# A change to a kernel

A Trainium2 kernel in raw Bass. Each change is traced through the code before it is run; then its result is given, and at the end why.

## The inputs

From the reference program:

~~~python
kernel_name = 'mk_seq_preln_d1_jaxref_r8_4b14d4'
_drawn_inputs = setup_inputs
def setup_inputs(seed: int=0):
    np.random.seed(seed)
    _w = jnp.asarray
    def _L0_attn_setup():
        import jax, jax.numpy as jnp
        import numpy as np
        HEADS = 16
        def _fm(t):
            return jax.nn.elu(t) + 1.0
        key = jax.random.key(seed)
        ks = jax.random.split(key, 9)
        B, N, D = (4, 1024, 128)
        s = 1.0 / np.sqrt(D)
        return {'x': jax.random.normal(ks[0], (B, N, D), dtype=jnp.float32), 'wq': jax.random.normal(ks[1], (D, D), dtype=jnp.float32) * s, 'bq': jnp.zeros((D,), dtype=jnp.float32), 'wk': jax.random.normal(ks[2], (D, D), dtype=jnp.float32) * s, 'bk': jnp.zeros((D,), dtype=jnp.float32), 'wv': jax.random.normal(ks[3], (D, D), dtype=jnp.float32) * s, 'bv': jnp.zeros((D,), dtype=jnp.float32), 'wo': jax.random.normal(ks[4], (D, D), dtype=jnp.float32) * s, 'bo': jnp.zeros((D,), dtype=jnp.float32)}
    _L0_attn_in = _L0_attn_setup()
    def _L0_ffn_setup():
        import jax, jax.numpy as jnp
        import numpy as np
        B, S, D, E, F = (2, 256, 128, 8, 512)
        key = jax.random.key(seed)
        ks = jax.random.split(key, 4)
        return {'hidden_states': jax.random.normal(ks[0], (B, S, D), dtype=jnp.float32), 'Wr': jax.random.normal(ks[1], (D, E), dtype=jnp.float32) * (1.0 / np.sqrt(D)), 'W1': jax.random.normal(ks[2], (E, D, F), dtype=jnp.float32) * (1.0 / np.sqrt(D)), 'b1': jnp.zeros((E, F), dtype=jnp.float32), 'W2': jax.random.normal(ks[3], (E, F, D), dtype=jnp.float32) * (1.0 / np.sqrt(F)), 'b2': jnp.zeros((E, D), dtype=jnp.float32)}
    _L0_ffn_in = _L0_ffn_setup()
    _d = {'L0_attn_x': _L0_attn_in['x'], 'L0_attn_wq': _L0_attn_in['wq'], 'L0_attn_bq': _L0_attn_in['bq'], 'L0_attn_wk': _L0_attn_in['wk'], 'L0_attn_bk': _L0_attn_in['bk'], 'L0_attn_wv': _L0_attn_in['wv'], 'L0_attn_bv': _L0_attn_in['bv'], 'L0_attn_wo': _L0_attn_in['wo'], 'L0_attn_bo': _L0_attn_in['bo'], 'L0_ffn_Wr': _L0_ffn_in['Wr'], 'L0_ffn_W1': _L0_ffn_in['W1'], 'L0_ffn_b1': _L0_ffn_in['b1'], 'L0_ffn_W2': _L0_ffn_in['W2'], 'L0_ffn_b2': _L0_ffn_in['b2']}
    _x0 = _d['L0_attn_x']
    _d['L0_attn_x'] = jax.random.normal(jax.random.fold_in(jax.random.key(seed), 1), (4, 512, 128), dtype=_x0.dtype)
    del _x0
    return _d
def setup_inputs(seed=0):
    import zlib
    import numpy as np
    out = dict(_drawn_inputs(seed))
    spreads = {'L0_attn_bq': (0.0, 2.0),
     'L0_attn_bk': (0.0, 2.0),
     'L0_attn_bv': (0.0, 0.1),
     'L0_attn_bo': (0.0, 0.1),
     'L0_ffn_b1': (0.0, 0.314),
     'L0_ffn_b2': (0.0, 0.1)}
    factors = {}
    for name, (base, spread) in spreads.items():
        noise = np.random.default_rng([zlib.crc32(name.encode()), seed]).standard_normal(out[name].shape)
        drawn = base * np.exp(spread * noise) if base else spread * noise
        out[name] = jnp.asarray(drawn.astype(out[name].dtype))
    for name, factor in factors.items():
        out[name] = (out[name] * factor).astype(out[name].dtype)
    return out
~~~

## The kernel

This version passes the check below. Parts that the changes do not touch are left out, as marked.

~~~python
from contextlib import ExitStack
import concourse.bass as bass
from concourse import mybir
F32 = mybir.dt.float32
F16 = mybir.dt.float16
BF16 = mybir.dt.bfloat16
I32 = mybir.dt.int32
U32 = mybir.dt.uint32
ALU = mybir.AluOpType
ACT = mybir.ActivationFunctionType
AX_X = mybir.AxisListType.X
P = 128
# ... lines 13 to 20 left out
def preln_linear_attention_moe(nc, x, wq, bq, wk, bk, wv, bv, wo, bo, Wr, W1, b1, W2, b2, out):
    B, N, D = x.shape
    E, _, F = W1.shape
    assert D == P and N % P == 0 and F % P == 0
    J = N // P
    T = B * J
    TOK = B * N
    HD = D // HEADS
# ... lines 29 to 34 stand in the diff
    REGION = TOK + P
    NV = D + 1
# ... lines 37 to 43 stand in the diff
        def ps(name, shape, dt=F32):
            return ctx.enter_context(nc.psum_tensor(name, shape, dt))
        def sem(name):
            return ctx.enter_context(nc.semaphore(name))
        rows_dram = nc.dram_tensor("routed_rows", [(E + 1) * REGION, ROW], F32, kind="Internal").ap()
        x_sb = sb("x_sb", [P, T, D])
        wq_sb = sb("wq_sb", [P, D])
        wkv_sb = sb("wkv_sb", [P, 2 * D])
# ... lines 52 to 58 stand in the diff
        bias_in = sb("bias_in", [P, 4 * D])
        bias_b = sb("bias_b", [P, 4 * D])
        bias_hi = sb("bias_hi", [P, 4 * D], BF16)
# ... lines 62 to 66 left out
        ident = sb("ident", [P, P])
        head_mask = sb("head_mask", [P, D])
        head_sel = sb("head_sel", [P, HEADS])
        before = sb("before", [P, P], F16)
# ... lines 71 to 81 stand in the diff
        mv1 = sb("mv1", [P, T, 2])
        ve1 = sb("ve1", [P, T])
        nm1 = sb("nm1", [P, T])
        rs1 = sb("rs1", [P, T])
# ... lines 86 to 94 stand in the diff
        den = sb("den", [P, T, HEADS])
        zed = sb("zed", [P, T, HEADS])
        sc = sb("sc", [P, T, D])
        scT = sb("scT", [P, T, D])
        st2 = sb("st2", [P, T, 6])
        mv2 = sb("mv2", [P, T, 2])
        ve2 = sb("ve2", [P, T])
        nm2 = sb("nm2", [P, T])
        rs2 = sb("rs2", [P, T])
        rows = sb("rows", [P, T, ROW])
        hT = sb("hT", [P, T, D])
        lmax = sb("lmax", [P, T])
        lm = sb("lm", [P, T, E])
        pick = sb("pick", [P, T, E])
        first = sb("first", [P, T])
        onehot = sb("onehot", [P, T, E], F16)
        total = sb("total", [P, B, E], F16)
        ex = sb("ex", [P, T, E])
# ... lines 113 to 140 stand in the diff
        bank |= {2: pair23[:, 0], 3: pair23[:, 1], 5: pair56[:, 0], 6: pair56[:, 1]}
        xnT_ps = bank[0]
        att_ps = bank[1]
        q_ps = bank[1]
# ... lines 145 to 152 left out
        cnt_ps = bank[0]
        warm_ps = bank[2]
        tT_ps = [bank[0], bank[4]]
        hid_ps = [bank[2], bank[3]]
        y_ps = [bank[5], bank[6]]
        x_in = [sem(f"x_in{b}") for b in range(B)]
        wq_in, wkv_in, bias_in_s, wo_in, wr_in = sem("wq_in"), sem("wkv_in"), sem("bias_in_s"), sem("wo_in"), sem("wr_in")
        b1_in, b2_in, w1_in, w2_in = sem("b1_in"), sem("b2_in"), sem("w1_in"), sem("w2_in")
        pool_set, pool_const = sem("pool_set"), sem("pool_const")
        masks_s, xnv_s, dve_const, bias_ch, bias_done = sem("masks_s"), sem("xnv_s"), sem("dve_const"), sem("bias_ch"), sem("bias_done")
        st1_s, mv1_s, ve1_s, rs1_s, nmr1_s, xn_s = sem("st1_s"), sem("mv1_s"), sem("ve1_s"), sem("rs1_s"), sem("nmr1_s"), sem("xn_s")
        xnT_mm, xnT_s = sem("xnT_mm"), sem("xnT_s")
        q_mm, eq_s, q_s = sem("q_mm"), sem("eq_s"), sem("q_s")
        kv_mm, ek_s, k_s, v_s = sem("kv_mm"), sem("ek_s"), sem("k_s"), sem("v_s")
        ks_mm, kvd_s = sem("ks_mm"), sem("kvd_s")
        nd_mm, den_s, zed_s, sc_s = sem("nd_mm"), sem("den_s"), sem("zed_s"), sem("sc_s")
        scT_mm, scT_s = sem("scT_mm"), sem("scT_s")
        att_mm, x1_s = sem("att_mm"), sem("x1_s")
        st2_s, mv2_s, ve2_s, rs2_s, h_s = sem("st2_s"), sem("mv2_s"), sem("ve2_s"), sem("rs2_s"), sem("h_s")
        hT_mm, hT_s = sem("hT_mm"), sem("hT_s")
# ... lines 173 to 203 stand in the diff
            sp.dma_start(x_sb[:, tiles(1), :], x_v[1]).then_inc(x_in[1], 16)
            for i, bias in enumerate((bq, bk, bv, bo)):
                sp.dma_start(bias_in[:, i * D:(i + 1) * D], bias.partition_broadcast(P)).then_inc(bias_in_s, 16)
            for b in range(2, B):
                sp.dma_start(x_sb[:, tiles(b), :], x_v[b]).then_inc(x_in[b], 16)
            sp.dma_start(wo_sb[:], wo).then_inc(wo_in, 16)
            sp.dma_start(wr_sb[:], Wr).then_inc(wr_in, 16)
            sp.dma_start(b1_rows[:], b1.rearrange("e (c p) -> (e c) p", p=P)).then_inc(b1_in, 16)
# ... lines 212 to 256 stand in the diff
            def cleared(ins):
                n[0] += 1
                ins.then_inc(pool_set, 1)
                pool.wait_ge(pool_set, n[0])
            def select(t, pattern, cm, op, fill, base=0):
                return pool.affine_select(out=t, in_=t, compare_op=op, fill=fill, base=base, pattern=pattern,
                                          channel_multiplier=cm)
            cleared(pool.memset(ident[:], 0.0))
            select(ident[:], [[-1, P]], 1, ALU.not_equal, 1.0).then_inc(pool_const, 1)
            pool.memset(minus_half[:], -0.5).then_inc(pool_const, 1)
            cleared(pool.memset(part_mask[:], 1.0))
            select(part_mask[:], [[0, 1]], -1, ALU.is_ge, 0.0, base=2).then_inc(masks_s, 1)
            cleared(pool.memset(part_step[:], -1.0))
            select(part_step[:], [[-1, 2]], 1, ALU.is_ge, 0.0, base=-1).then_inc(masks_s, 1)
            def ln_scale(b, mv_s, mv, ve_s, ve, nm, rs_s, rs):
                pool.wait_ge(mv_s, J * (b + 1))
                pool.tensor_scalar(ve[:, tiles(b)], mv[:, tiles(b), 1], LN_EPS, None, ALU.add).then_inc(ve_s, 1)
                pool.tensor_scalar(nm[:, tiles(b)], mv[:, tiles(b), 0], -1.0, None, ALU.mult).then_inc(ve_s, 1)
# ... lines 275 to 277 left out
            def ln1(b):
                ln_scale(b, mv1_s, mv1, ve1_s, ve1, nm1, rs1_s, rs1)
                pool.tensor_tensor(nmr1[:, tiles(b)], nm1[:, tiles(b)], rs1[:, tiles(b)], ALU.mult).then_inc(nmr1_s, 1)
            def ln2(b):
# ... lines 282 to 284 left out
                    return
                ln_scale(b, mv2_s, mv2, ve2_s, ve2, nm2, rs2_s, rs2)
                for t in range(b * J, (b + 1) * J):
# ... lines 288 to 309 stand in the diff
            cleared(select(hm, [[-HD, HEADS], [0, HD]], 1, ALU.is_ge, 0.0))
            cleared(select(hm, [[HD, HEADS], [0, HD]], -1, ALU.is_ge, 0.0, base=HD - 1))
            cleared(pool.memset(head_sel[:], 1.0))
            cleared(select(head_sel[:], [[-HD, HEADS]], 1, ALU.is_ge, 0.0))
            select(head_sel[:], [[HD, HEADS]], -1, ALU.is_ge, 0.0, base=HD - 1).then_inc(pool_const, 1)
            ln1(1)
            cleared(pool.memset(before[:], 1.0))
            select(before[:], [[1, P]], -1, ALU.is_gt, 0.0).then_inc(pool_const, 1)
            pool.iota(region[:], pattern=[[0, J], [-1, E]], base=E, channel_multiplier=0,
                      allow_small_or_imprecise_dtypes=True).then_inc(pool_const, 1)
            ln1(2)
            ln1(3)
            pool.wait_ge(dve_const, 6)
            pool.iota(rows[:, :, D + NUMBER].bitcast(I32), pattern=[[N, B], [1, J]], base=0, channel_multiplier=J)\
# ... lines 324 to 336 stand in the diff
            ln2(1)
            scatter_rows(0)
            ln2(2)
# ... lines 340 to 343 left out
            for i in range(SLOT_TILES):
                scatter_output(i)
        @block.scalar
        def _(act):
# ... lines 348 to 350 left out
            act.preload_act_table(ACT.Exp)
            def normalise(b):
                act.wait_ge(x_in[b], 16)
                act.wait_ge(nmr1_s, b + 1)
                for t in range(b * J, (b + 1) * J - (VEC if b == 0 else 0)):
                    act.activation(xn[:, t, :], x_sb[:, t, :], ACT.Identity, bias=nmr1[:, t:t + 1],
                                   scale=rs1[:, t:t + 1]).then_inc(xn_s, 1)
            def copy_xnT(b):
                act.wait_ge(xnT_mm, b + 1)
# ... lines 360 to 372 stand in the diff
                act.copy(scT[:, tiles(b), :], scT_ps[:].rearrange("p (j d) -> p j d", j=J)).then_inc(scT_s, 1)
            def copy_hT(b):
                act.wait_ge(hT_mm, b + 1)
                act.copy(hT[:, tiles(b), :], hT_ps[:].rearrange("p (j d) -> p j d", j=J)).then_inc(hT_s, 1)
            def exp_logits(b):
                act.wait_ge(lm_s, b + 1)
                act.activation(ex[:, tiles(b), :], lm[:, tiles(b), :], ACT.Exp).then_inc(ex_s, 1)
# ... lines 380 to 394 left out
                if s == B:
                    exp_logits(s - 2)
            exp_logits(B - 1)
# ... lines 398 to 427 stand in the diff
            dve.memset(ones16[:], 1.0).then_inc(dve_const, 1)
            dve.memset(ones_e[:], 1.0).then_inc(dve_const, 1)
            dve.memset(v_sb[:, :, D:NV], 1.0).then_inc(dve_const, 1)
            dve.memset(rows[:, :, 2 * D:ROW], 0.0).then_inc(dve_const, 1)
            dve.memset(pad_rows[:], 0.0).then_inc(dve_const, 1)
# ... lines 433 to 441 left out
            def bias_parts():
                c = [0]
                def step(ins):
                    c[0] += 1
                    ins.then_inc(bias_ch, 1)
                    dve.wait_ge(bias_ch, c[0])
                dve.wait_ge(bias_in_s, 64)
                dve.wait_ge(masks_s, 2)
                dve.tensor_scalar(bias_b[:, 2 * D:], bias_in[:, 2 * D:], part_mask[:], None, ALU.mult)\
                    .then_inc(bias_ch, 1)
                c[0] += 1
                step(dve.tensor_scalar(bias_b[:, 0:2 * D], bias_in[:, 0:2 * D], 1.0, part_mask[:], ALU.add, ALU.mult))
                step(dve.tensor_copy(bias_hi[:], bias_b[:]))
                step(dve.scalar_tensor_tensor(out=bias_rest[:], in0=bias_hi[:], scalar=part_step[:, 0:1],
                                              in1=bias_b[:], op0=ALU.mult, op1=ALU.add))
                step(dve.tensor_copy(bias_mid[:], bias_rest[:]))
                dve.scalar_tensor_tensor(out=bias_rows[:], in0=bias_mid[:], scalar=part_step[:, 1:2],
# ... lines 459 to 472 stand in the diff
                if b == 0:
                    dve.wait_ge(pool_const, 3)
                dve.tensor_tensor(kvd[:, b, 0:D], ks_ps[:, 0:D], head_mask[:], ALU.mult).then_inc(kvd_s, 1)
                dve.tensor_scalar(kvd[:, b, D:ND], head_sel[:], ks_ps[:, D:NV], None, ALU.mult).then_inc(kvd_s, 1)
            def attend(b):
                dve.wait_ge(nd_mm, b + 1)
                dve.tensor_scalar(den[:, tiles(b), :], nd_ps[:, :, D:ND], DEN_EPS, None, ALU.add).then_inc(den_s, 1)
# ... lines 480 to 482 left out
                dve.tensor_tensor(sc[:, tiles(b), :].rearrange("p j (h e) -> p j h e", e=HD),
                                  nd_ps[:, :, 0:D].rearrange("p j (h e) -> p j h e", e=HD),
                                  zed[:, tiles(b), :].unsqueeze(3).broadcast_to([P, J, HEADS, HD]), ALU.mult)\
                    .then_inc(sc_s, 1)
            def residual(b):
                dve.wait_ge(att_mm, b + 1)
                dve.tensor_tensor(rows[:, tiles(b), D:2 * D], att_ps[:].rearrange("p (j d) -> p j d", j=J),
                                  x_sb[:, tiles(b), :], ALU.add).then_inc(x1_s, 1)
                dve.wait_ge(x1_s, b + 1)
                moments(b * J, rows[:, :, D:2 * D], st2_s, st2, mv2_s, mv2)
            def last_scales(b):
                dve.wait_ge(mv2_s, J * (b + 1))
                dve.tensor_scalar(ve2[:, tiles(b)], mv2[:, tiles(b), 1], LN_EPS, None, ALU.add).then_inc(ve2_s, 1)
                dve.tensor_scalar(nm2[:, tiles(b)], mv2[:, tiles(b), 0], -1.0, None, ALU.mult).then_inc(ve2_s, 1)
            def last_rows(b):
                dve.wait_ge(ve2_s, 2 * (b + 1))
                dve.wait_ge(rs2_s, b + 1)
                for t in range(b * J, (b + 1) * J):
                    dve.tensor_scalar(rows[:, t, 0:D], rows[:, t, D:2 * D], nm2[:, t:t + 1], rs2[:, t:t + 1],
                                      ALU.add, ALU.mult).then_inc(h_s, 1)
            def route(b):
                ts = tiles(b)
                lg = lg_ps.rearrange("p (j e) -> p j e", j=J)
                dve.wait_ge(lg_mm, b + 1)
                dve.tensor_reduce(lmax[:, ts], lg, AX_X, ALU.max).then_inc(lmax_s, 1)
# ... lines 508 to 511 left out
                if b == 0:
                    dve.wait_ge(pool_const, 5)
                dve.scalar_tensor_tensor(out=pick[:, ts, :], in0=lm[:, ts, :], scalar=0.0, in1=region[:],
                                         op0=ALU.is_equal, op1=ALU.mult).then_inc(pick_s, 1)
                dve.wait_ge(pick_s, b + 1)
                dve.tensor_reduce(first[:, ts], pick[:, ts, :], AX_X, ALU.max).then_inc(first_s, 1)
# ... lines 518 to 521 left out
                with nc.allow_low_precision(reason="counts up to the tiles of a batch"):
                    dve.tensor_reduce(total[:, b, :], onehot[:, ts, :].rearrange("p j e -> p e j"), AX_X, ALU.add)\
                        .then_inc(total_s, 1)
            def top_probability(b):
                dve.wait_ge(ex_s, b + 1)
                dve.tensor_reduce(exsum[:, tiles(b)], ex[:, tiles(b), :], AX_X, ALU.add).then_inc(exsum_s, 1)
                dve.wait_ge(exsum_s, b + 1)
                dve.reciprocal(rows[:, tiles(b), 2 * D], exsum[:, tiles(b)]).then_inc(prob_s, 1)
            def slots(b):
                ts = tiles(b)
                if b < B - 1:
                    dve.wait_ge(rk_mm, b + 1)
                dve.tensor_tensor(rk_m[:, ts, :], rk_ps.rearrange("p (j e) -> p j e", j=J),
                                  onehot[:, ts, :], ALU.mult).then_inc(rkm_s, 1)
# ... lines 536 to 543 stand in the diff
            for t in range(J - VEC, J):
                dve.tensor_scalar(xn[:, t, :], x_sb[:, t, :], rs1[:, t:t + 1], nmr1[:, t:t + 1], ALU.mult, ALU.add)\
                    .then_inc(xnv_s, 1)
# ... lines 547 to 573 left out
            top_probability(B - 1)
            c = [0]
            def step(ins):
# ... lines 577 to 658 stand in the diff
                if b == 0:
                    pe.wait_ge(pool_const, 1)
                else:
                    pe.wait_ge(xnT_s, b)
                for j in range(J):
# ... lines 664 to 669 left out
                    last = pe.transpose(xnT_ps[:, j * P:(j + 1) * P], xn[:, b * J + j, :], ident[:])
                last.then_inc(xnT_mm, 1)
            def product_ks(b):
# ... lines 673 to 678 left out
                for j in range(J):
                    t = b * J + j
                    last = pe.matmul(ks_ps[:, 0:NV], k_sb[:, t, :], v_sb[:, t, :], start=j == 0, stop=j == J - 1)
                last.then_inc(ks_mm, 1)
            def product_q(b):
# ... lines 684 to 693 left out
                pe.matmul(q_ps[:], bias_rows[:, 0:D], ones_bf[:], start=False, stop=True).then_inc(q_mm, 1)
            def product_kv(b):
# ... lines 696 to 700 left out
                for j in range(J):
                    dst = kv_ps[:, j, :]
                    pe.matmul(dst, xnT[:, b * J + j, :], wkv_sb[:], start=True, stop=False)
                    last = pe.matmul(dst, ones_bf[:, 0:P], bias_rows[:, D:3 * D], start=False, stop=True)
                    if j % 2:
                        last.then_inc(kv_mm, 1)
            def product_nd(b):
# ... lines 708 to 711 left out
                for j in range(J):
                    last = pe.matmul(nd_ps[:, j, 0:ND], qT[:, b, j * P:(j + 1) * P],
                                     kvd[:, b, :], start=True, stop=True)
                last.then_inc(nd_mm, 1)
            def scores_T(b):
# ... lines 717 to 719 left out
                for j in range(J):
                    last = pe.transpose(scT_ps[:, j * P:(j + 1) * P], sc[:, b * J + j, :], ident[:])
                last.then_inc(scT_mm, 1)
            def rows_T(b):
                pe.wait_ge(kvd_s, 2 * min(b + 2, B))
                for j in range(J):
                    pe.wait_ge(h_s, b * J + j + 1)
                    last = pe.transpose(hT_ps[:, j * P:(j + 1) * P], rows[:, b * J + j, 0:D], ident[:])
                last.then_inc(hT_mm, 1)
            def product_o(b):
# ... lines 730 to 733 left out
                for j in range(J):
                    dst = att_ps[:, j * D:(j + 1) * D]
                    pe.matmul(dst, scT[:, b * J + j, :], wo_sb[:], start=True, stop=False)
                    last = pe.matmul(dst, ones_bf[:, 0:P], bias_rows[:, 3 * D:4 * D], start=False, stop=True)
                last.then_inc(att_mm, 1)
            def logits(b):
# ... lines 740 to 745 left out
                for j in range(J):
                    last = pe.matmul(lg_ps[:, j * E:(j + 1) * E], hT[:, b * J + j, :], wr_sb[:], start=True, stop=True)
                last.then_inc(lg_mm, 1)
            def rank_sums(b):
                if b == 0:
                    pe.wait_ge(pool_const, 4)
                pe.wait_ge(onehot_s, b + 1)
                pe.wait_ge(xnT_s, B)
                if b >= 1:
                    pe.wait_ge(rkm_s, b)
# ... lines 756 to 762 left out
                for j in range(J - 1):
                    last = pe.matmul(rk[:, (j + 1) * E:].rearrange("p (j e) -> p j e", e=E), ones16[:],
                                     onehot[:, t0 + j:t0 + j + 1, :].broadcast_to([P, J - 1 - j, E]), start=False,
                                     stop=j == J - 2)
                if b < B - 1:
                    last.then_inc(rk_mm, 1)
                    return
                for a in range(B):
                    last = pe.matmul(cnt_ps[:, CNT:CNT + E], ones16[:], total[:, a, :], start=a == 0, stop=a == B - 1)
                last.then_inc(cnt_mm, 1)
# ... lines 773 to 811 left out
            pe.wait_ge(sc_s, B)
            pe.transpose(b1_ps[:, 0:E * FC], b1_rows[:], ident[0:E * FC, 0:E * FC]).then_inc(b1_mm, 1)
# ... lines 814 to 862 stand in the diff
    import numpy as _np
    import concourse.bacc as _bacc
# ... lines 865 to 873 left out
    args.append(nc.dram_tensor("out_0_dram", shape, _mybir.dt.float32, kind="ExternalOutput").ap())
# ... lines 875 to 877 left out
~~~

## The check

Each version is built for the chip and then run in the instruction-level simulator with its race detector on. The run must end, and the outputs must be finite and agree with the reference within bounds. A version can fail by a data race, a semaphore race, a deadlock, NaN or inf, wrong values, a read of memory that it has not written, or a refusal by the build. The simulator fills memory that was never written with NaN and refuses most reads of bytes that still belong to an earlier tile. The race detector takes semaphore waits and drains, with what follows from them, as order. Queue order serves between TensorE's matmuls and transposes, except in the row-tile case below; on another engine it does not order a compute instruction's write after an earlier compute instruction's read, whatever the distance. It also counts as data races, when nothing orders them, two engines on one PSUM bank and 32-partition quadrant, reads included; two matmuls from different row tiles of one tiling mode into one bank and quadrant; and two Pool instructions in which different Q7 cores both read or both write the same 16 partitions, the cores being counted from each operand's start partition. A wait on an engine's compute instruction covers its earlier compute instructions. Most reads of SBUF or PSUM bytes last written under another tensor's name are refused, padding included.

## Change 1, to the kernel above

~~~diff
--- before.py
+++ after.py
@@ -29,6 +29,8 @@
     FC = F // P
     SLOT_TILES = T + E - 1
     RING = 4
+    W1_RING = 3
+    SHIFT = 7
     PROB, NUMBER = D, D + 1
     TAIL = D + 4
     ROW = D + TAIL
@@ -37,7 +39,7 @@
     ND = D + HEADS
     CNT = J * E
     SKIP = 2 * TOK
-    FAR = (E + 1) * REGION
+    assert P == 1 << SHIFT
     with ExitStack() as ctx:
         def sb(name, shape, dt=F32):
             return ctx.enter_context(nc.sbuf_tensor(name, shape, dt))
@@ -52,7 +54,7 @@
         wo_sb = sb("wo_sb", [P, D])
         wr_sb = sb("wr_sb", [P, E])
         w1_sb = sb("w1_sb", [P, E, F])
-        w2_sb = sb("w2_sb", [P, E, FC, D])
+        w2_sb = [sb(f"w2_sb{c}", [P, E, D]) for c in range(FC)]
         b1_rows = sb("b1_rows", [E * FC, P])
         b1_sb = sb("b1_sb", [P, E * FC])
         b2_sb = sb("b2_sb", [P, E * D])
@@ -71,11 +73,9 @@
         ones16 = sb("ones16", [P, P], F16)
         ones_bf = sb("ones_bf", [P, N], BF16)
         region = sb("region", [P, J, E])
-        region_row = sb("region_row", [1, E])
-        tile_row0 = sb("tile_row0", [1, SLOT_TILES])
-        tile_thr = sb("tile_thr", [1, E, T])
-        tile_no = sb("tile_no", [1, SLOT_TILES, E])
-        ones_e = sb("ones_e", [1, E])
+        tile_row0 = sb("tile_row0", [P, SLOT_TILES])
+        tile_no = sb("tile_no", [P, SLOT_TILES, E - 1])
+        ones_e = sb("ones_e", [P, E])
         pad_rows = sb("pad_rows", [P, ROW])
         minus_half = sb("minus_half", [P, J])
         st1 = sb("st1", [P, T, 6])
@@ -86,9 +86,9 @@
         nmr1 = sb("nmr1", [P, T])
         xn = sb("xn", [P, T, D])
         xnT = sb("xnT", [P, T, D])
-        e_q = sb("e_q", [P, B, N])
+        e_q = sb("e_q", [P, 2, N])
         qT = sb("qT", [P, B, N])
-        e_k = sb("e_k", [P, T, D])
+        e_k = sb("e_k", [P, 2 * J, D])
         k_sb = sb("k_sb", [P, T, D])
         v_sb = sb("v_sb", [P, T, NV])
         kvd = sb("kvd", [P, B, ND])
@@ -113,28 +113,26 @@
         exsum = sb("exsum", [P, T])
         rk_m = sb("rk_m", [P, T, E])
         rank = sb("rank", [P, T])
-        slot = sb("slot", [P, T], I32)
-        pad_at = sb("pad_at", [1, E], I32)
-        over = sb("over", [1, E, T])
-        tiles_e = sb("tiles_e", [1, E])
-        tiles_incl = sb("tiles_incl", [1, E])
-        past = sb("past", [1, SLOT_TILES, E])
-        tile_expert = sb("tile_expert", [1, SLOT_TILES], I32)
-        skip_e = sb("skip_e", [1, E - 1])
-        skipped = sb("skipped", [1, SLOT_TILES, E - 1])
-        skipped_n = sb("skipped_n", [1, SLOT_TILES])
-        start_own = sb("start_own", [1, SLOT_TILES])
-        bound = sb("bound", [1, SLOT_TILES])
-        tile_start = sb("tile_start", [1, SLOT_TILES], I32)
-        slot_h = sb("slot_h", [P, RING, D])
-        slot_x = sb("slot_x", [P, RING, TAIL])
+        slot_at = sb("slot_at", [P, T], I32)
+        count_up = sb("count_up", [P, E], I32)
+        tiles_e = sb("tiles_e", [P, E], I32)
+        tiles_incl = sb("tiles_incl", [P, E])
+        past = sb("past", [P, SLOT_TILES, E - 1])
+        tile_expert = sb("tile_expert", [P, SLOT_TILES + 1], I32)
+        step_e = sb("step_e", [P, 2, E - 1])
+        stepped = sb("stepped", [P, 2, SLOT_TILES, E - 1])
+        stepped_n = sb("stepped_n", [P, 2, SLOT_TILES])
+        start_own = sb("start_own", [P, SLOT_TILES])
+        last_first = sb("last_first", [P, 1])
+        tile_start = sb("tile_start", [P, SLOT_TILES + 1], I32)
+        again = sb("again", [P, SLOT_TILES])
+        skip_row = sb("skip_row", [P, SLOT_TILES], I32)
+        part_no = sb("part_no", [P, 1])
+        slot = sb("slot", [P, SLOT_TILES, ROW])
         tT = sb("tT", [P, RING, P])
-        w1_st = sb("w1_st", [P, 2, F])
-        w2_st = sb("w2_st", [P, 2, FC, D])
-        b1_st = sb("b1_st", [P, 2, FC])
+        w1_st = sb("w1_st", [P, W1_RING, F])
         hid = sb("hid", [P, 2, FC, P])
-        yb = sb("yb", [P, RING, D])
-        y_sb = sb("y_sb", [P, RING, D])
+        yb = sb("yb", [P, 2, D])
         pair23 = ps("bank23", [P, 2, 512])
         pair56 = ps("bank56", [P, 2, 512])
         bank = {i: ps(f"bank{i}", [P, 512]) for i in (0, 1, 4, 7)}
@@ -173,31 +171,24 @@
         lg_mm, lmax_s, lm_s, pick_s, first_s, onehot_s, total_s = (sem("lg_mm"), sem("lmax_s"), sem("lm_s"), sem("pick_s"),
                                                                   sem("first_s"), sem("onehot_s"), sem("total_s"))
         ex_s, exsum_s, prob_s = sem("ex_s"), sem("exsum_s"), sem("prob_s")
-        rk_mm, rkm_s, rank_s, slot_s, number_s = sem("rk_mm"), sem("rkm_s"), sem("rank_s"), sem("slot_s"), sem("number_s")
+        rk_mm, rkm_s, rank_s, slot_at_s, number_s = sem("rk_mm"), sem("rkm_s"), sem("rank_s"), sem("slot_at_s"), sem("number_s")
         rows_out, pads_out = sem("rows_out"), sem("pads_out")
-        cnt_mm, route_ch, pad_at_s, tile_expert_s, tile_start_s = (sem("cnt_mm"), sem("route_ch"), sem("pad_at_s"),
-                                                                   sem("tile_expert_s"), sem("tile_start_s"))
+        cnt_mm, route_ch, tile_expert_s, tile_start_s = (sem("cnt_mm"), sem("route_ch"), sem("tile_expert_s"),
+                                                         sem("tile_start_s"))
         b1_mm, b1_s = sem("b1_mm"), sem("b1_s")
-        slot_h_in = [sem(f"slot_h_in{r}") for r in range(RING)]
-        slot_x_in = [sem(f"slot_x_in{r}") for r in range(RING)]
-        y_out = [sem(f"y_out{r}") for r in range(RING)]
-        tT_mm, tT_s, w1_s, b1st_s, w2_s = sem("tT_mm"), sem("tT_s"), sem("w1_s"), sem("b1st_s"), sem("w2_s")
+        slot_in = [sem(f"slot_in{i}") for i in range(SLOT_TILES)]
+        y_out = sem("y_out")
+        tT_mm, tT_s, w1_s = sem("tT_mm"), sem("tT_s"), sem("w1_s")
         hid_mm, hid_s, y_mm, yb_s, y_s = sem("hid_mm"), sem("hid_s"), sem("y_mm"), sem("yb_s"), sem("y_s")
         block = ctx.enter_context(nc.Block())
         x_v = x.rearrange("b (p j) d -> b p j d", j=J)
         out_flat = out.rearrange("b n d -> (b n) d")
         def tiles(b):
             return slice(b * J, (b + 1) * J)
-        def tile_values(engine, table, i, n, top):
-            cols = table[0:1, i:i + n] if isinstance(i, int) else table[0:1, bass.ds(i, n)]
+        def tile_values(engine, table, top):
             return nc.values_load_multi_w_load_instructions(
-                cols, engines=[engine], min_val=0, max_val=top,
+                table[0:1, 0:SLOT_TILES], engines=[engine], min_val=0, max_val=top,
                 skip_runtime_bounds_check_because="sums of counts of tokens and tiles, which the shapes bound")[1]
-        def pad_experts(eng, engine, experts):
-            eng.wait_ge(number_s, 2)
-            eng.wait_ge(pad_at_s, 1)
-            for at in tile_values(engine, pad_at, experts[0], len(experts), (E + 1) * REGION - P):
-                eng.dma_start(rows_dram[bass.ds(at, P), :], pad_rows[:]).then_inc(pads_out, 16)
         @block.sync
         def _(sp):
             sp.dma_start(x_sb[:, tiles(0), :], x_v[0]).then_inc(x_in[0], 16)
@@ -212,45 +203,19 @@
             for h in range(2):
                 es = slice(h * E // 2, (h + 1) * E // 2)
                 sp.dma_start(w1_sb[:, es, :], W1[es].rearrange("e d f -> d e f")).then_inc(w1_in, 16)
-            for e in range(E):
-                sp.dma_start(w2_sb[:, e], W2[e].rearrange("(c p) d -> p c d", p=P)).then_inc(w2_in, 16)
+            for c in range(FC):
+                sp.dma_start(w2_sb[c][:], W2[:, c * P:(c + 1) * P, :].rearrange("e p d -> p e d")).then_inc(w2_in, 16)
             sp.dma_start(b2_sb[:], b2.rearrange("e d -> (e d)").partition_broadcast(P)).then_inc(b2_in, 16)
-            pad_experts(sp, mybir.EngineType.SP, range(E // 2))
-            def first_rows(i, n):
-                return tile_values(mybir.EngineType.SP, tile_start, i, n, (E + 1) * REGION - P)
-            def load_h(at, r, transposed):
-                if transposed is not None:
-                    sp.wait_ge(tT_mm, transposed)
-                sp.dma_start(slot_h[:, r, :], rows_dram[bass.ds(at, P), 0:D]).then_inc(slot_h_in[r], 16)
-            def load_x(at, r, old):
-                if old is not None:
-                    sp.wait_ge(y_out[r], old)
-                sp.dma_start(slot_x[:, r, :], rows_dram[bass.ds(at, P), D:ROW]).then_inc(slot_x_in[r], 16)
+            sp.wait_ge(number_s, 2)
+            sp.dma_start(rows_dram.rearrange("(r n) c -> r n c", n=REGION)[0:E, REGION - P:, :].rearrange("r p c -> p r c"),
+                         pad_rows[:].unsqueeze(1).broadcast_to([P, E, ROW])).then_inc(pads_out, 16)
             sp.wait_ge(tile_start_s, 1)
+            at = tile_values(mybir.EngineType.SP, tile_start, (E + 1) * REGION - P)
+            sp.wait_ge(pads_out, 16)
             sp.wait_ge(rows_out, 16 * T)
-            sp.wait_ge(pads_out, 16 * E)
-            at = first_rows(0, RING)
-            for i in range(RING):
-                load_h(at[i], i, None)
-            load_x(at[0], 0, None)
-            ahead = first_rows(RING, RING - 1)
-            for i in range(RING - 1):
-                load_h(ahead[i], i, i + 1)
-                load_x(at[i + 1], i + 1, None)
-            loops = (SLOT_TILES - 2 * RING + 1) // RING
-            with sp.Fori(0, loops) as m:
-                at = first_rows(m * RING + RING, RING + 3)
-                for r in range(RING):
-                    load_h(at[r + 3], (r + 3) % RING, m * RING + r + RING)
-                    load_x(at[r], r, m * 16 + 16)
-            done = (loops + 1) * RING
-            at = first_rows(done, SLOT_TILES - done)
-            for i in range(done, SLOT_TILES):
-                if i + 3 < SLOT_TILES:
-                    load_h(at[i + 3 - done], (i + 3) % RING, i + 4 - RING)
-                load_x(at[i - done], i % RING, i // RING * 16)
-            for r in range(RING):
-                sp.wait_ge(y_out[r], 16 * ((SLOT_TILES - r + RING - 1) // RING))
+            for i in range(SLOT_TILES):
+                sp.dma_start(slot[:, i, :], rows_dram[bass.ds(at[i], P), :]).then_inc(slot_in[i], 16)
+            sp.wait_ge(y_out, 16 * SLOT_TILES)
         @block.gpsimd
         def _(pool):
             n = [0]
@@ -288,22 +253,21 @@
                     pool.tensor_scalar(rows[:, t, 0:D], rows[:, t, D:2 * D], nm2[:, t:t + 1], rs2[:, t:t + 1],
                                        ALU.add, ALU.mult).then_inc(h_s, 1)
             def scatter_rows(b):
-                pool.wait_ge(slot_s, b + 1)
+                pool.wait_ge(slot_at_s, b + 1)
                 pool.wait_ge(prob_s, b + 1)
                 pool.wait_ge(h_s, J * (b + 1))
                 for t in range(b * J, (b + 1) * J):
                     pool.indirect_dma_start(
-                        out=rows_dram, out_offset=bass.IndirectOffsetOnAxis(ap=slot[:, t:t + 1].bitcast(U32), axis=0),
+                        out=rows_dram, out_offset=bass.IndirectOffsetOnAxis(ap=slot_at[:, t:t + 1].bitcast(U32), axis=0),
                         in_=rows[:, t, :], in_offset=None, bounds_check=(E + 1) * REGION - 1, oob_is_err=False)\
                         .then_inc(rows_out, 16)
             def scatter_output(i):
-                r = i % RING
                 pool.wait_ge(y_s, i + 1)
                 pool.indirect_dma_start(
                     out=out_flat,
-                    out_offset=bass.IndirectOffsetOnAxis(ap=slot_x[:, r, NUMBER:NUMBER + 1].bitcast(U32), axis=0),
-                    in_=y_sb[:, r, :], in_offset=None, bounds_check=TOK - 1, oob_is_err=False)\
-                    .then_inc(y_out[r], 16)
+                    out_offset=bass.IndirectOffsetOnAxis(ap=slot[:, i, D + NUMBER:D + NUMBER + 1].bitcast(U32), axis=0),
+                    in_=slot[:, i, D:2 * D], in_offset=None, bounds_check=TOK - 1, oob_is_err=False)\
+                    .then_inc(y_out, 16)
             ln1(0)
             cleared(pool.memset(head_mask[:], 1.0))
             hm = head_mask[:].rearrange("p (h e) -> p h e", e=HD)
@@ -324,13 +288,11 @@
                 .then_inc(number_s, 1)
             pool.iota(pad_rows[:, D + NUMBER:D + NUMBER + 1].bitcast(I32), pattern=[[0, 1]], base=SKIP,
                       channel_multiplier=0).then_inc(number_s, 1)
-            pool.iota(region_row[:], pattern=[[-REGION, E]], base=E * REGION, channel_multiplier=0,
-                      allow_small_or_imprecise_dtypes=True).then_inc(pool_const, 1)
             pool.iota(tile_row0[:], pattern=[[P, SLOT_TILES]], base=E * REGION, channel_multiplier=0,
                       allow_small_or_imprecise_dtypes=True).then_inc(pool_const, 1)
-            pool.iota(tile_thr[:], pattern=[[0, E], [P, T]], base=0, channel_multiplier=0,
+            pool.iota(part_no[:], pattern=[[0, 1]], base=0, channel_multiplier=1,
                       allow_small_or_imprecise_dtypes=True).then_inc(pool_const, 1)
-            pool.iota(tile_no[:], pattern=[[1, SLOT_TILES], [0, E]], base=0, channel_multiplier=0,
+            pool.iota(tile_no[:], pattern=[[1, SLOT_TILES], [0, E - 1]], base=0, channel_multiplier=0,
                       allow_small_or_imprecise_dtypes=True).then_inc(pool_const, 1)
             pool.wait_ge(number_s, 1)
             ln2(0)
@@ -360,13 +322,14 @@
                 act.copy(xnT[:, tiles(b), :], xnT_ps[:].rearrange("p (j d) -> p j d", j=J)).then_inc(xnT_s, 1)
             def exp_q(b):
                 act.wait_ge(q_mm, b + 1)
-                act.activation(e_q[:, b, :], q_ps[:], ACT.Exp, bias=-1.0).then_inc(eq_s, 1)
+                act.activation(e_q[:, b % 2, :], q_ps[:], ACT.Exp, bias=-1.0).then_inc(eq_s, 1)
             def exp_k_copy_v(b):
                 for h in range(2):
                     act.wait_ge(kv_mm, 2 * b + h + 1)
                     ts = slice(b * J + 2 * h, b * J + 2 * h + 2)
                     kv = kv_ps[:, 2 * h:2 * h + 2, :]
-                    act.activation(e_k[:, ts, :], kv[:, :, 0:D], ACT.Exp, bias=-1.0).then_inc(ek_s, 1)
+                    es = slice(b % 2 * J + 2 * h, b % 2 * J + 2 * h + 2)
+                    act.activation(e_k[:, es, :], kv[:, :, 0:D], ACT.Exp, bias=-1.0).then_inc(ek_s, 1)
                     act.copy(v_sb[:, ts, 0:D], kv[:, :, D:2 * D]).then_inc(v_s, 1)
             def copy_scT(b):
                 act.wait_ge(scT_mm, b + 1)
@@ -398,30 +361,24 @@
             act.wait_ge(b1_mm, 1)
             act.copy(b1_sb[:], b1_ps[:, 0:E * FC]).then_inc(b1_s, 1)
             act.preload_act_table(ACT.Gelu)
-            pad_experts(act, mybir.EngineType.Activation, range(E // 2, E))
-            def copy_tT(i, r, k):
+            act.wait_ge(tile_expert_s, 1)
+            expert = tile_values(mybir.EngineType.Activation, tile_expert, E - 1)
+            def copy_tT(i):
                 act.wait_ge(tT_mm, i + 1)
-                act.copy(tT[:, r, :], tT_ps[k][:, 0:P]).then_inc(tT_s, 1)
-            def gelu(i, k):
+                act.copy(tT[:, i % RING, :], tT_ps[i % 2][:, 0:P]).then_inc(tT_s, 1)
+            def gelu(i):
                 act.wait_ge(hid_mm, i + 1)
-                act.wait_ge(b1st_s, i + 1)
                 for c in range(FC):
-                    act.activation(hid[:, k, c, :], hid_ps[k][:, c * P:(c + 1) * P], ACT.Gelu,
-                                   bias=b1_st[:, k, c:c + 1]).then_inc(hid_s, 1)
-            copy_tT(0, 0, 0)
-            copy_tT(1, 1, 1)
-            gelu(0, 0)
-            loops = (SLOT_TILES - 2) // RING
-            with act.Fori(0, loops) as m:
-                for r in range(RING):
-                    i = m * RING + r
-                    copy_tT(i + 2, (r + 2) % RING, r % 2)
-                    gelu(i + 1, (r + 1) % 2)
-            for i in range(loops * RING, SLOT_TILES):
+                    act.activation(hid[:, i % 2, c, :], hid_ps[i % 2][:, c * P:(c + 1) * P], ACT.Gelu,
+                                   bias=b1_sb[:, bass.ds(expert[i] * FC + c, 1)]).then_inc(hid_s, 1)
+            copy_tT(0)
+            copy_tT(1)
+            gelu(0)
+            for i in range(SLOT_TILES):
                 if i + 2 < SLOT_TILES:
-                    copy_tT(i + 2, (i + 2) % RING, i % 2)
+                    copy_tT(i + 2)
                 if i + 1 < SLOT_TILES:
-                    gelu(i + 1, (i + 1) % 2)
+                    gelu(i + 1)
         @block.vector
         def _(dve):
             dve.memset(ones_bf[:], 1.0).then_inc(dve_const, 1)
@@ -459,14 +416,15 @@
                                          in1=bias_rest[:], op0=ALU.mult, op1=ALU.add).then_inc(bias_done, 1)
             def feature_q(b):
                 dve.wait_ge(eq_s, b + 1)
-                dve.scalar_tensor_tensor(out=qT[:, b, :], in0=e_q[:, b, :], scalar=1.0, in1=q_ps[:], op0=ALU.min,
+                dve.scalar_tensor_tensor(out=qT[:, b, :], in0=e_q[:, b % 2, :], scalar=1.0, in1=q_ps[:], op0=ALU.min,
                                          op1=ALU.max).then_inc(q_s, 1)
             def feature_k(b):
                 for h in range(2):
                     ts = slice(b * J + 2 * h, b * J + 2 * h + 2)
+                    es = slice(b % 2 * J + 2 * h, b % 2 * J + 2 * h + 2)
                     kv = kv_ps[:, 2 * h:2 * h + 2, :]
                     dve.wait_ge(v_s, 2 * b + h + 1)
-                    dve.scalar_tensor_tensor(out=k_sb[:, ts, :], in0=e_k[:, ts, :], scalar=1.0, in1=kv[:, :, 0:D],
+                    dve.scalar_tensor_tensor(out=k_sb[:, ts, :], in0=e_k[:, es, :], scalar=1.0, in1=kv[:, :, 0:D],
                                              op0=ALU.min, op1=ALU.max).then_inc(k_s, 1)
             def head_blocks(b):
                 dve.wait_ge(ks_mm, b + 1)
@@ -536,8 +494,8 @@
                 dve.wait_ge(rkm_s, b + 1)
                 dve.tensor_reduce(rank[:, ts], rk_m[:, ts, :], AX_X, ALU.add).then_inc(rank_s, 1)
                 dve.wait_ge(rank_s, b + 1)
-                dve.scalar_tensor_tensor(out=slot[:, ts], in0=first[:, ts], scalar=float(REGION), in1=rank[:, ts],
-                                         op0=ALU.mult, op1=ALU.add).then_inc(slot_s, 1)
+                dve.scalar_tensor_tensor(out=slot_at[:, ts], in0=first[:, ts], scalar=float(REGION), in1=rank[:, ts],
+                                         op0=ALU.mult, op1=ALU.add).then_inc(slot_at_s, 1)
             moments1(0)
             moments1(1)
             dve.wait_ge(nmr1_s, 1)
@@ -577,82 +535,60 @@
                 c[0] += 1
                 ins.then_inc(route_ch, 1)
                 dve.wait_ge(route_ch, c[0])
-            dve.wait_ge(pool_const, 9)
+            dve.wait_ge(pool_const, 8)
             dve.wait_ge(cnt_mm, 1)
-            cnt = cnt_ps[0:1, CNT:CNT + E]
-            dve.tensor_tensor(pad_at[:], cnt, region_row[:], ALU.add).then_inc(pad_at_s, 1)
+            cnt = cnt_ps[:, CNT:CNT + E]
             slots(B - 1)
-            step(dve.tensor_tensor(over[:], cnt.unsqueeze(2).broadcast_to([1, E, T]), tile_thr[:], ALU.is_gt))
-            step(dve.tensor_reduce(tiles_e[:], over[:], AX_X, ALU.add))
+            step(dve.tensor_scalar(count_up[:], cnt, float(P - 1), None, ALU.add))
+            step(dve.tensor_scalar(tiles_e[:], count_up[:], SHIFT, None, ALU.logical_shift_right))
+            dve.scalar_tensor_tensor(out=step_e[:, 1, :], in0=cnt[:, 1:E], scalar=float(P - 1 - REGION),
+                                     in1=count_up[:, 0:E - 1], op0=ALU.add, op1=ALU.subtract).then_inc(route_ch, 1)
+            c[0] += 1
             step(dve.tensor_tensor_scan(tiles_incl[:], ones_e[:], tiles_e[:], 0.0, ALU.mult, ALU.add))
             step(dve.tensor_tensor(past[:], tile_no[:],
-                                   tiles_incl[:].unsqueeze(1).broadcast_to([1, SLOT_TILES, E]), ALU.is_ge))
+                                   tiles_incl[:, 0:E - 1].unsqueeze(1).broadcast_to([P, SLOT_TILES, E - 1]), ALU.is_ge))
             with nc.allow_low_precision(reason="whole numbers up to the number of experts"):
-                dve.tensor_reduce(tile_expert[:], past[:, :, 0:E - 1], AX_X, ALU.add).then_inc(tile_expert_s, 1)
-            step(dve.tensor_scalar(skip_e[:], tiles_e[:, 0:E - 1], float(-P), float(-REGION), ALU.mult, ALU.add))
-            step(dve.tensor_tensor(skipped[:], past[:, :, 0:E - 1],
-                                   skip_e[:].unsqueeze(1).broadcast_to([1, SLOT_TILES, E - 1]), ALU.mult))
-            step(dve.tensor_reduce(skipped_n[:], skipped[:], AX_X, ALU.add))
-            step(dve.tensor_tensor(start_own[:], skipped_n[:], tile_row0[:], ALU.add))
-            step(dve.tensor_scalar(bound[:], past[:, :, E - 2], float(-FAR), cnt_ps[0:1, CNT + E - 1:CNT + E],
-                                   ALU.mult, ALU.add))
-            dve.scalar_tensor_tensor(out=tile_start[:], in0=bound[:], scalar=float(FAR + REGION), in1=start_own[:],
-                                     op0=ALU.add, op1=ALU.min).then_inc(tile_start_s, 1)
-            def experts_of(i, n):
-                return tile_values(mybir.EngineType.DVE, tile_expert, i, n, E - 1)
-            def stage_w1(e, k, old):
-                if old is not None:
-                    dve.wait_ge(hid_mm, old + 1)
-                dve.tensor_copy(w1_st[:, k, :], w1_sb[:].rearrange("p e f -> p (e f)")[:, bass.ds(e * F, F)])\
-                    .then_inc(w1_s, 1)
-            def stage_w2(e, k, old):
-                if old is not None:
-                    dve.wait_ge(y_mm, old + 1)
-                dve.tensor_copy(b1_st[:, k, :], b1_sb[:, bass.ds(e * FC, FC)]).then_inc(b1st_s, 1)
-                dve.tensor_copy(w2_st[:, k].rearrange("p c d -> p (c d)"),
-                                w2_sb[:].rearrange("p e c d -> p (e c d)")[:, bass.ds(e * F, F)]).then_inc(w2_s, 1)
-            def output_rows(i, e, r, k, old):
+                dve.tensor_reduce(tile_expert[:, 0:SLOT_TILES], past[:], AX_X, ALU.add).then_inc(tile_expert_s, 1)
+            dve.tensor_scalar(last_first[:], count_up[:, 0:1], float(E * REGION - P - (P - 1)), None, ALU.add)\
+                .then_inc(route_ch, 1)
+            c[0] += 1
+            step(dve.tensor_scalar(step_e[:, 0, :], tiles_e[:, 0:E - 1], float(-P), float(-REGION), ALU.mult, ALU.add))
+            step(dve.tensor_tensor(stepped[:], past[:].unsqueeze(1).broadcast_to([P, 2, SLOT_TILES, E - 1]),
+                                   step_e[:].unsqueeze(2).broadcast_to([P, 2, SLOT_TILES, E - 1]), ALU.mult))
+            step(dve.tensor_reduce(stepped_n[:], stepped[:], AX_X, ALU.add))
+            step(dve.tensor_tensor(start_own[:], stepped_n[:, 0, :], tile_row0[:], ALU.add))
+            dve.scalar_tensor_tensor(out=tile_start[:, 0:SLOT_TILES], in0=stepped_n[:, 1, :], scalar=last_first[:],
+                                     in1=start_own[:], op0=ALU.add, op1=ALU.min).then_inc(tile_start_s, 1)
+            step(dve.scalar_tensor_tensor(out=again[:], in0=stepped_n[:, 1, :], scalar=last_first[:], in1=start_own[:],
+                                          op0=ALU.add, op1=ALU.subtract))
+            step(dve.tensor_scalar(again[:], again[:], part_no[:], 0.0, ALU.add, ALU.is_lt))
+            dve.tensor_scalar(skip_row[:], again[:], float(SKIP), None, ALU.mult).then_inc(route_ch, 1)
+            dve.wait_ge(tile_expert_s, 1)
+            expert = tile_values(mybir.EngineType.DVE, tile_expert, E - 1)
+            def stage_w1(i):
+                if i >= W1_RING:
+                    dve.wait_ge(hid_mm, i - W1_RING + 1)
+                dve.tensor_copy(w1_st[:, i % W1_RING, :],
+                                w1_sb[:].rearrange("p e f -> p (e f)")[:, bass.ds(expert[i] * F, F)]).then_inc(w1_s, 1)
+            def output_rows(i):
                 dve.wait_ge(y_mm, i + 1)
-                if old is not None:
-                    dve.wait_ge(y_out[r], old)
-                dve.tensor_tensor(yb[:, r, :], y_ps[k][:, 0:D], b2_sb[:, bass.ds(e * D, D)], ALU.add).then_inc(yb_s, 1)
+                dve.tensor_tensor(yb[:, i % 2, :], y_ps[i % 2][:, 0:D], b2_sb[:, bass.ds(expert[i] * D, D)], ALU.add)\
+                    .then_inc(yb_s, 1)
+                at = slot[:, i, D + NUMBER:D + NUMBER + 1].bitcast(I32)
+                dve.tensor_tensor(at, at, skip_row[:, i:i + 1], ALU.max)
                 dve.wait_ge(yb_s, i + 1)
-                dve.scalar_tensor_tensor(out=y_sb[:, r, :], in0=yb[:, r, :], scalar=slot_x[:, r, PROB:PROB + 1],
-                                         in1=slot_x[:, r, 0:D], op0=ALU.mult, op1=ALU.add).then_inc(y_s, 1)
-            dve.wait_ge(tile_expert_s, 1)
+                dve.scalar_tensor_tensor(out=slot[:, i, D:2 * D], in0=yb[:, i % 2, :],
+                                         scalar=slot[:, i, D + PROB:D + PROB + 1], in1=slot[:, i, D:2 * D],
+                                         op0=ALU.mult, op1=ALU.add).then_inc(y_s, 1)
             dve.wait_ge(w1_in, 32)
-            dve.wait_ge(b1_s, 1)
-            es = experts_of(0, RING + 3)
-            for i in range(2):
-                stage_w1(es[i], i, None)
-            dve.wait_ge(w2_in, 16 * E)
+            for i in range(W1_RING):
+                stage_w1(i)
             dve.wait_ge(b2_in, 16)
-            for i in range(2):
-                stage_w2(es[i], i, None)
-            stage_w1(es[2], 0, 0)
-            for i in range(RING):
-                dve.wait_ge(slot_x_in[i], 16)
-                output_rows(i, es[i], i, i % 2, None)
-                stage_w2(es[i + 2], i % 2, i)
-                stage_w1(es[i + 3], (i + 1) % 2, i + 1)
-            loops = (SLOT_TILES - 3) // RING
-            with dve.Fori(1, loops) as m:
-                es = experts_of(m * RING, RING + 3)
-                for r in range(RING):
-                    i = m * RING + r
-                    dve.wait_ge(slot_x_in[r], (m + 1) * 16)
-                    output_rows(i, es[r], r, r % 2, m * 16)
-                    stage_w2(es[r + 2], r % 2, i)
-                    stage_w1(es[r + 3], (r + 1) % 2, i + 1)
-            done = loops * RING
-            es = experts_of(done, SLOT_TILES - done)
-            for i in range(done, SLOT_TILES):
-                dve.wait_ge(slot_x_in[i % RING], (i // RING + 1) * 16)
-                output_rows(i, es[i - done], i % RING, i % 2, i // RING * 16)
-                if i + 2 < SLOT_TILES:
-                    stage_w2(es[i + 2 - done], i % 2, i)
-                if i + 3 < SLOT_TILES:
-                    stage_w1(es[i + 3 - done], (i + 1) % 2, i + 1)
+            for i in range(SLOT_TILES):
+                if i + W1_RING < SLOT_TILES:
+                    stage_w1(i + W1_RING)
+                dve.wait_ge(slot_in[i], 16)
+                output_rows(i)
         @block.tensor
         def _(pe):
             def normalised_T(b):
@@ -814,49 +750,43 @@
             keep_warm(WARM_LAST[5])
             rank_sums(B - 1)
             keep_warm(WARM_ROUTING)
-            def slots_T(i, r, k, turn):
-                if not (isinstance(i, int) and i < 2):
+            pe.wait_ge(tile_expert_s, 1)
+            expert = tile_values(mybir.EngineType.PE, tile_expert, E - 1)
+            def slots_T(i):
+                if i >= 2:
                     pe.wait_ge(tT_s, i - 1)
-                pe.wait_ge(slot_h_in[r], turn * 16)
-                pe.transpose(tT_ps[k][:, 0:P], slot_h[:, r, :], ident[:]).then_inc(tT_mm, 1)
-            def hidden(i, r, k):
+                pe.wait_ge(slot_in[i], 16)
+                pe.transpose(tT_ps[i % 2][:, 0:P], slot[:, i, 0:D], ident[:]).then_inc(tT_mm, 1)
+            def hidden(i):
                 pe.wait_ge(tT_s, i + 1)
                 pe.wait_ge(w1_s, i + 1)
-                if not (isinstance(i, int) and i < 2):
+                if i >= 2:
                     pe.wait_ge(hid_s, (i - 1) * FC)
                 for c in range(FC):
-                    last = pe.matmul(hid_ps[k][:, c * P:(c + 1) * P], w1_st[:, k, c * P:(c + 1) * P], tT[:, r, :],
-                                     start=True, stop=True)
+                    last = pe.matmul(hid_ps[i % 2][:, c * P:(c + 1) * P], w1_st[:, i % W1_RING, c * P:(c + 1) * P],
+                                     tT[:, i % RING, :], start=True, stop=True)
                 last.then_inc(hid_mm, 1)
-            def down(i, k):
+            def down(i):
+                if i == 0:
+                    pe.wait_ge(w2_in, 16 * FC)
                 pe.wait_ge(hid_s, (i + 1) * FC)
-                pe.wait_ge(w2_s, i + 1)
-                if not (isinstance(i, int) and i < 2):
+                if i >= 2:
                     pe.wait_ge(yb_s, i - 1)
                 for c in range(FC):
-                    last = pe.matmul(y_ps[k][:, 0:D], hid[:, k, c, :], w2_st[:, k, c, :], start=c == 0, stop=c == FC - 1)
+                    last = pe.matmul(y_ps[i % 2][:, 0:D], hid[:, i % 2, c, :],
+                                     w2_sb[c][:].rearrange("p e d -> p (e d)")[:, bass.ds(expert[i] * D, D)],
+                                     start=c == 0, stop=c == FC - 1)
                 last.then_inc(y_mm, 1)
             pe.wait_ge(b1_s, 1)
-            slots_T(0, 0, 0, 1)
-            slots_T(1, 1, 1, 1)
-            hidden(0, 0, 0)
-            for i in range(2):
-                slots_T(i + 2, i + 2, i % 2, 1)
-                hidden(i + 1, i + 1, (i + 1) % 2)
-                down(i, i % 2)
-            loops = (SLOT_TILES - 4) // RING
-            with pe.Fori(0, loops) as m:
-                for r in range(RING):
-                    i = m * RING + r + 2
-                    slots_T(i + 2, r, r % 2, m + 2)
-                    hidden(i + 1, (r + 3) % RING, (r + 1) % 2)
-                    down(i, r % 2)
-            for i in range(loops * RING + 2, SLOT_TILES):
+            slots_T(0)
+            slots_T(1)
+            hidden(0)
+            for i in range(SLOT_TILES):
                 if i + 2 < SLOT_TILES:
-                    slots_T(i + 2, (i + 2) % RING, i % 2, (i + 2) // RING + 1)
+                    slots_T(i + 2)
                 if i + 1 < SLOT_TILES:
-                    hidden(i + 1, (i + 1) % RING, (i + 1) % 2)
-                down(i, i % 2)
+                    hidden(i + 1)
+                down(i)
 _INS = ['L0_attn_x', 'L0_attn_wq', 'L0_attn_bq', 'L0_attn_wk', 'L0_attn_bk', 'L0_attn_wv', 'L0_attn_bv', 'L0_attn_wo',
         'L0_attn_bo', 'L0_ffn_Wr', 'L0_ffn_W1', 'L0_ffn_b1', 'L0_ffn_W2', 'L0_ffn_b2']
 def kernel(**inputs):
~~~

### Trace

1. Hunks in order, with B=4, J=4, T=16, E=8, FC=4, P=D=128, TOK=2048, REGION=2176, ROW=260, SLOT_TILES=23.
- Constants: `W1_RING = 3`, `SHIFT = 7`; `FAR` goes.
- `w2_sb` becomes four [P, 8, 128] tensors.
- Routing tables grow from one partition to 128; `tile_thr` and `region_row` go.
- `e_q` and `e_k` become two-batch rings.
- `slot` becomes [P, 23, 260]; `slot_h`, `slot_x`, `w2_st`, `b1_st`, `y_sb` go; `yb` has 2 slots.
- SP: one pad DMA, 23 register values, 23 loads.
- Pool: scatter from `slot`; iotas `tile_row0`, `part_no`, `tile_no`.
- ACT: unrolled loop, register-held bias.
- DVE: `slot_at`, new routing arithmetic, `again`/`skip_row`, unrolled loop.
- PE: unrolled loop, register-held moving operand.

2. Space. `slot` is 23·260·4 = 23,920 bytes, and `w1_st` adds 2,048. Removed: `slot_h`/`slot_x` 4,160, `w2_st` 4,096, `b1_st` 32, `y_sb` 2,048, half of `yb` 1,024, and 4,096 each from `e_q` and `e_k`. The small tables nearly cancel, so growth is about 6 KB. The declared tensors total about 200,000 bytes against roughly 212,992 usable. That leaves more than 5 KiB.

3. `e_q[:, b % 2, :]`: can ACT at b=2 overwrite slot 0 before `feature_q(0)` has read it? `exp_q(2)` waits `q_mm` 3, thus `product_q(2)`, which overwrites the single bank `q_ps`. The wait for that is in left-out lines. Since `feature_q(1)` reads the same bank, and the kernel before the change needed that ordering for PSUM, batch 1's DVE read precedes `q_mm` 3, and batch 0's read is earlier still. For `e_k` half h, `kv_mm` 2b+h+1 gives the same chain through `kv_ps`. Neither order rests on the removed slots.

4. Pads. The destination is the last 128 rows of regions 0..7, that is, the rows just before regions 1..8. Expert e has base (8-e)·2176 and ranks at most 2047, and pads start at 2048 in a region, so scatter and pad rows are disjoint. `pad_rows` is complete after `number_s` 2, because Pool waited `dve_const` 6 first. One DMA gives `pads_out` 16, and SP waits 16 plus `rows_out` 256. The broadcast source is legal, and each destination element is named once.

5. Routing arithmetic. `count_up` = cnt+127 in int32, and a shift by 7 gives ceil(cnt/128). Is the immediate 7 legal for the shift? The Trainium skill's page "DVE: scalar operands, raw-bit mode, write accounting and state across instructions" says logical shifts work on raw bits and the immediate is a raw pattern. An integer 7 on int32 data is the right form; its encoding by the builder is not printed.
`step_e[:, 1]` = cnt[e+1] + 127 - 2176 - cnt[e] - 127 = cnt[e+1] - cnt[e] - 2176. `last_first` = cnt0 + 127 + 17408 - 255 = cnt0 + 17280 = base0 + cnt0 - 128. The prefix sum yields base_e + cnt_e - 128. `step_e[:, 0]` gives own start base_e + 128·(local tile).
Middle tile: own start is the smaller. Last tile: the bound is. With cnt=50 the window starts 78 rows before the base, in pads. Range: minimum 2176-128 = 2048; maximum 17408+2048-128 = 19328, below the limit 19456. Every row read is a token row or a pad row, so none is unwritten.

6. Do overlapping windows scatter one token twice? `again` = (bound - own) + p < 0. For cnt=200, tile 1 has own=base+128 and bound=base+72, so p<56 is masked; those rows are tile 0's. Tiles after the last real one have bound - own <= -128, so all p<=127 are masked. In a middle tile the difference is >= 0, so nothing is masked. Masked rows receive max(number, 4096), beyond `bounds_check` 2047, and are dropped. No DRAM row gets two writers.

7. DVE order in routing. `pool_const`: 5 through `region`, then `tile_row0` 6, `part_no` 7, `tile_no` 8; DVE waits 8. `route_ch`: count_up 1, tiles 2, step_e[1] 3 (no wait), scan 4, past 5, last_first 6 (no wait), step_e[0] 7, stepped 8, reduce 9, start_own 10, again 11 and 12, skip_row 13. Later waits 4 and 7 cover the unwaited ones before their readers. `stepped` takes three free dims per operand, shapes [P,2,23,7]. The scan mixes fp32 and int32, each converted on read, with values small and exact. `cnt_ps` spans 128 partitions, as `ones16[:]` is [P, P].

8. `skip_row` has no direct wait. The first `output_rows` waits `y_mm` 1, which follows `hid_mm` and `w1_s` 1, a DVE copy issued after `skip_row`; a wait on it covers the earlier write. `at` is updated without an increment, but Pool waits `y_s` i+1, a later DVE instruction. Integers to 4096 survive fp32.

9. Bank 0: `slots_T(0)` writes it after DVE reads `cnt`. Its `slot_in[0]` wait follows `tile_start_s`, after all `cnt` and rank reads.

10. `yb` ring of 2: does `yb(2)` overwrite what the final op of tile 0 still reads? Queue order does not serve on DVE. Tile 1 does `dve.wait_ge(yb_s, 2)`, met by an instruction issued after tile 0's final op; that covers the read. In general the wait for i in tile i-1 does it, also at i=22. `slot` has 23 private entries: PE reads columns 0:128, DVE writes 128:256 and 257. The load is covered by `slot_in[i]`.

11. W1 ring. `stage_w1(3)` waits `hid_mm` 1, freeing slot 0; `stage_w1(12)` waits 10; `stage_w1(22)` waits 20. PE `hidden(i)` waits `w1_s` i+1. Progress: at DVE i the wait is for `hidden(i)`, and PE before it needs at most `yb_s` i-3. `down(i)` needs `hidden(i+1)` with `w1_s` i+2, already staged to i+4 copies. At i=22 neither `slots_T` nor `hidden` is asked for. No cycle.
PSUM alternation: `down(i)` waits `yb_s` i-1, `hidden(i)` waits `hid_s` 4(i-1), `slots_T(i)` waits `tT_s` i-1, each the reader two tiles back. `hid` and `tT` rewrites by ACT wait for PE instructions issued after the old reads.

12. Removed staging. `b1_sb` is ACT's own write; `hid_mm` 1 follows PE's `b1_s` wait, so Gelu's bias is ordered. Column e·4+c matches `(e c)`. `w2_sb[c]` holds partition p of chunk c, matching `hid[:, k, c, :]`; PE waits `w2_in` 64, all four DMAs. `b2_in` 16 is waited. `y_out` shares one semaphore, but only the total 368 is waited, so no intermediate count is misread.

13. Remaining build doubts: 23 live register values per engine, where the old code held 7, and register-held bias and moving operands. The Trainium skill does not say how many registers the build allows, and nothing printed refuses these operands.

14. No data, semaphore or value fault was found. The riskiest new access is the rewrite of `yb[:, i % 2, :]`, closed by the preceding tile's `dve.wait_ge(yb_s, i + 1)`; the double scatter is closed by `again`. The forecast is a pass, with register pressure as the residual risk.

Verdict before the run: it passes the check (chance of passing: 84 in 100).

### Result

The version passed the check.

## Why change 1 passed

A near version failed with a data race:

~~~text
RaceCondition: Single-core race (core 0)
WRITE(out_0_dram) without proper synchronization with prior op WRITE(out_0_dram) that updates y_out to 32, but this WRITE only waited on y_out >= 0. Both are SDMA packets (numbered per (queue, engine) ring, over the whole run, in the order their producers registered them): prior is packet #17 on SWDGE queue 0 (qPoolDynamic) engine 11; current is packet #18 on SWDGE queue 0 (qPoolDynamic) engine 0: different SDMA engines of one queue, and nothing but a waited semaphore orders packets across engines. Remedy: wait the earlier DMA's semaphore before issuing the later one, or keep every packet of o [cut]
[cut]
~~~

From that version to this one (the hunks that bear on the fault; 2 others are left out):

~~~diff
--- before.py
+++ after.py
@@ -115,15 +115,18 @@
         rank = sb("rank", [P, T])
         slot_at = sb("slot_at", [P, T], I32)
-        count_up = sb("count_up", [1, E], I32)
-        tiles_e = sb("tiles_e", [1, E], I32)
-        tiles_incl = sb("tiles_incl", [1, E])
-        past = sb("past", [1, SLOT_TILES, E - 1])
-        tile_expert = sb("tile_expert", [1, SLOT_TILES + 1], I32)
-        step_e = sb("step_e", [1, 2, E - 1])
-        stepped = sb("stepped", [1, 2, SLOT_TILES, E - 1])
-        stepped_n = sb("stepped_n", [1, 2, SLOT_TILES])
-        start_own = sb("start_own", [1, SLOT_TILES])
-        last_first = sb("last_first", [1, 1])
-        tile_start = sb("tile_start", [1, SLOT_TILES + 1], I32)
+        count_up = sb("count_up", [P, E], I32)
+        tiles_e = sb("tiles_e", [P, E], I32)
+        tiles_incl = sb("tiles_incl", [P, E])
+        past = sb("past", [P, SLOT_TILES, E - 1])
+        tile_expert = sb("tile_expert", [P, SLOT_TILES + 1], I32)
+        step_e = sb("step_e", [P, 2, E - 1])
+        stepped = sb("stepped", [P, 2, SLOT_TILES, E - 1])
+        stepped_n = sb("stepped_n", [P, 2, SLOT_TILES])
+        start_own = sb("start_own", [P, SLOT_TILES])
+        last_first = sb("last_first", [P, 1])
+        tile_start = sb("tile_start", [P, SLOT_TILES + 1], I32)
+        again = sb("again", [P, SLOT_TILES])
+        skip_row = sb("skip_row", [P, SLOT_TILES], I32)
+        part_no = sb("part_no", [P, 1])
         slot = sb("slot", [P, SLOT_TILES, ROW])
         tT = sb("tT", [P, RING, P])
@@ -288,4 +291,6 @@
             pool.iota(tile_row0[:], pattern=[[P, SLOT_TILES]], base=E * REGION, channel_multiplier=0,
                       allow_small_or_imprecise_dtypes=True).then_inc(pool_const, 1)
+            pool.iota(part_no[:], pattern=[[0, 1]], base=0, channel_multiplier=1,
+                      allow_small_or_imprecise_dtypes=True).then_inc(pool_const, 1)
             pool.iota(tile_no[:], pattern=[[1, SLOT_TILES], [0, E - 1]], base=0, channel_multiplier=0,
                       allow_small_or_imprecise_dtypes=True).then_inc(pool_const, 1)
@@ -531,7 +536,7 @@
                 ins.then_inc(route_ch, 1)
                 dve.wait_ge(route_ch, c[0])
-            dve.wait_ge(pool_const, 7)
+            dve.wait_ge(pool_const, 8)
             dve.wait_ge(cnt_mm, 1)
-            cnt = cnt_ps[0:1, CNT:CNT + E]
+            cnt = cnt_ps[:, CNT:CNT + E]
             slots(B - 1)
             step(dve.tensor_scalar(count_up[:], cnt, float(P - 1), None, ALU.add))
@@ -549,10 +554,14 @@
             c[0] += 1
             step(dve.tensor_scalar(step_e[:, 0, :], tiles_e[:, 0:E - 1], float(-P), float(-REGION), ALU.mult, ALU.add))
-            step(dve.tensor_tensor(stepped[:], past[:].unsqueeze(1).broadcast_to([1, 2, SLOT_TILES, E - 1]),
-                                   step_e[:].unsqueeze(2).broadcast_to([1, 2, SLOT_TILES, E - 1]), ALU.mult))
+            step(dve.tensor_tensor(stepped[:], past[:].unsqueeze(1).broadcast_to([P, 2, SLOT_TILES, E - 1]),
+                                   step_e[:].unsqueeze(2).broadcast_to([P, 2, SLOT_TILES, E - 1]), ALU.mult))
             step(dve.tensor_reduce(stepped_n[:], stepped[:], AX_X, ALU.add))
             step(dve.tensor_tensor(start_own[:], stepped_n[:, 0, :], tile_row0[:], ALU.add))
             dve.scalar_tensor_tensor(out=tile_start[:, 0:SLOT_TILES], in0=stepped_n[:, 1, :], scalar=last_first[:],
                                      in1=start_own[:], op0=ALU.add, op1=ALU.min).then_inc(tile_start_s, 1)
+            step(dve.scalar_tensor_tensor(out=again[:], in0=stepped_n[:, 1, :], scalar=last_first[:], in1=start_own[:],
+                                          op0=ALU.add, op1=ALU.subtract))
+            step(dve.tensor_scalar(again[:], again[:], part_no[:], 0.0, ALU.add, ALU.is_lt))
+            dve.tensor_scalar(skip_row[:], again[:], float(SKIP), None, ALU.mult).then_inc(route_ch, 1)
             dve.wait_ge(tile_expert_s, 1)
             expert = tile_values(mybir.EngineType.DVE, tile_expert, E - 1)
@@ -566,4 +575,6 @@
                 dve.tensor_tensor(yb[:, i % 2, :], y_ps[i % 2][:, 0:D], b2_sb[:, bass.ds(expert[i] * D, D)], ALU.add)\
                     .then_inc(yb_s, 1)
+                at = slot[:, i, D + NUMBER:D + NUMBER + 1].bitcast(I32)
+                dve.tensor_tensor(at, at, skip_row[:, i:i + 1], ALU.max)
                 dve.wait_ge(yb_s, i + 1)
                 dve.scalar_tensor_tensor(out=slot[:, i, D:2 * D], in0=yb[:, i % 2, :],
~~~

The place most likely to break is the output scatter. `tile_start` takes the minimum of the own start and base + count - 128, so an expert's last window slides back over rows an earlier tile already held. With a count of 200, tile 1 starts at base + 72 and repeats rows 72 to 127. Tiles after the last real one reread expert 7's last window. `scatter_output(i)` waits only `y_s`, and no scatter waits an earlier one's `y_out`, so output order rests on no token being written twice.

`again` is 1 where (bound - own) + p < 0. `skip_row` makes that 4096, and `dve.tensor_tensor(at, at, skip_row[:, i:i + 1], ALU.max)` lifts the row number beyond `bounds_check=TOK - 1`, so the repeat is dropped. Pool's `y_s` wait covers that write. The tables need all 128 partitions because the mask differs per row.

The near version lacks `again`, `skip_row` and the `max`. Its message names two writes of `out_0_dram`, the later having waited only `y_out >= 0`, on different SDMA engines; likely consecutive tiles sharing a token. The rule is in the message and the DMA skill page: only a waited semaphore orders packets across engines. The scatters' waits are the same here; disjoint rows protect them.

On a chip. No chip run of this version is shown, and a pass in the simulator leaves that open.

The trace in hindsight. The forecast was right. Step 6 decided it: it asked whether overlapping windows scatter a token twice and closed this with `again`, recounted as p < 56 for a count of 200 and all p for surplus tiles. Step 13 is false in "where the old code held 7": the old DVE and SP code fetched up to 7 values, ACT fetched 4 for its pads, and PE fetched none. The pass settles its doubts about register count and register-held operands, and step 5's about the shift immediate, for this build and simulator only. Step 3 rests on left-out waits in `product_q` and `product_kv`. Step 2's total of about 200,000 bytes was not itemised and includes left-out tensors.

To carry over. When fixed-size windows are slid back to stay inside a region and their rows are scattered without waits between the scatters, check that every repeated row, surplus windows included, is masked out before the scatter reads its index.
